# Running part of the deferred layer-1 neighbour sums inside the main tile loop, through two staging buffers and extra turns of the PSUM slot sequence

A Trainium2 kernel in raw Bass, reviewed for correctness before it was run.

## The reference

~~~python
import numpy as np
import jax
import jax.numpy as jnp
def _softmax(x, axis=-1):
    return jax.nn.softmax(x, axis=axis)
def _gelu(x):
    return jax.nn.gelu(x, approximate=True)
def _silu(x):
    return jax.nn.silu(x)
def _sigmoid(x):
    return jax.nn.sigmoid(x)
def _layernorm(x, axis=-1, eps=1e-05):
    m = jnp.mean(x, axis=axis, keepdims=True)
    v = jnp.var(x, axis=axis, keepdims=True)
    return (x - m) / jnp.sqrt(v + eps)
def _scatter_add(tgt, idx, src, axis=0):
    return tgt.at[idx].add(src)
def _segment_sum(src, seg, n):
    return jax.ops.segment_sum(src, seg, n)
kernel_name = 'mk_gnn_resnorm_d2_gnn_r8_638852'
def setup_inputs(seed: int=0):
    np.random.seed(seed)
    _w = jnp.asarray
    def _rec_inputs():
        import jax
        import jax.numpy as jnp
        _gk = jax.random.key(seed)
        x = -0.000202 + 1 * jax.random.normal(jax.random.fold_in(_gk, 1), (6250, 128), jnp.float32)
        src = jax.random.randint(jax.random.fold_in(_gk, 2), (200000,), 0, 6250, jnp.int32)
        dst = jax.random.randint(jax.random.fold_in(_gk, 3), (200000,), 0, 6250, jnp.int32)
        _o = jnp.argsort(dst, stable=True)
        src = src[_o]
        dst = dst[_o]
        edge_type_200 = jax.random.randint(jax.random.fold_in(_gk, 13), (200000,), 0, 200, jnp.int32)
        return (x, src, dst, edge_type_200)
    x, src, dst, edge_type_200 = _rec_inputs()
    def _L0_gnn_setup():
        import jax, jax.numpy as jnp
        import numpy as np
        N, E, D, R = (6250, 100000, 128, 200)
        key = jax.random.key(seed)
        ks = jax.random.split(key, 8)
        h = jax.random.normal(ks[0], (N, D), jnp.float32)
        emb_rel = jax.random.normal(ks[1], (R, D), jnp.float32)
        loop_weight = jax.random.normal(ks[2], (D, D), jnp.float32) * 0.05
        attn_fc_w = jax.random.normal(ks[3], (D, 3 * D), jnp.float32) * 0.05
        attn_fc2_w = jax.random.normal(ks[4], (1, D), jnp.float32) * 0.05
        src = jax.random.randint(ks[5], (E,), 0, N)
        dst = jax.random.randint(ks[6], (E,), 0, N)
        etype = jax.random.randint(ks[7], (E,), 0, R)
        return {'h': h, 'emb_rel': emb_rel, 'loop_weight': loop_weight, 'attn_fc_w': attn_fc_w, 'attn_fc2_w': attn_fc2_w, 'src': src, 'dst': dst, 'etype': etype}
    _L0_gnn_all = _L0_gnn_setup()
    _L0_gnn_in = {k: v for k, v in _L0_gnn_all.items() if k in ('emb_rel', 'loop_weight', 'attn_fc_w', 'attn_fc2_w')}
    del _L0_gnn_all
    def _L1_gnn_setup():
        import jax, jax.numpy as jnp
        import numpy as np
        N_NODES = 12500
        N_EDGES = 80000
        N_RELS = 200
        D = 128
        RRELU_SLOPE = (1.0 / 8.0 + 1.0 / 3.0) / 2.0
        def rrelu(x):
            return jnp.where(x >= 0, x, x * RRELU_SLOPE)
        def _layer(h, e_h, src, dst, iso_mask, norm, W_r, W_sl, W_el):
            self_msg = jnp.where(iso_mask[:, None], h @ W_el, h @ W_sl)
            msg = (e_h + h[src]) @ W_r
            agg = jax.ops.segment_sum(msg, dst, num_segments=h.shape[0])
            return rrelu(agg * norm + self_msg)
        key = jax.random.key(seed)
        ks = jax.random.split(key, 12)
        inp = {'ent_embed': jax.random.normal(ks[0], (N_NODES, D), dtype=jnp.float32), 'rel_embed': jax.random.normal(ks[1], (N_RELS, D), dtype=jnp.float32), 'norm': jax.random.uniform(ks[2], (N_NODES, 1), dtype=jnp.float32), 'src': jax.random.randint(ks[3], (N_EDGES,), 0, N_NODES), 'dst': jax.random.randint(ks[4], (N_EDGES,), 0, N_NODES), 'rel_id': jax.random.randint(ks[5], (N_EDGES,), 0, N_RELS)}
        scale = 1.0 / np.sqrt(D)
        for i, name in enumerate(['W_r1', 'W_sl1', 'W_el1', 'W_r2', 'W_sl2', 'W_el2']):
            inp[name] = jax.random.uniform(ks[6 + i], (D, D), dtype=jnp.float32, minval=-scale, maxval=scale)
        return inp
    _L1_gnn_all = _L1_gnn_setup()
    _L1_gnn_in = {k: v for k, v in _L1_gnn_all.items() if k in ('rel_embed', 'W_r1', 'W_sl1', 'W_el1', 'W_r2', 'W_sl2', 'W_el2')}
    del _L1_gnn_all
    return {'x': x, 'src': src, 'dst': dst, 'edge_type_200': edge_type_200, 'L0_gnn_emb_rel': _L0_gnn_in['emb_rel'], 'L0_gnn_loop_weight': _L0_gnn_in['loop_weight'], 'L0_gnn_attn_fc_w': _L0_gnn_in['attn_fc_w'], 'L0_gnn_attn_fc2_w': _L0_gnn_in['attn_fc2_w'], 'L1_gnn_rel_embed': _L1_gnn_in['rel_embed'], 'L1_gnn_W_r1': _L1_gnn_in['W_r1'], 'L1_gnn_W_sl1': _L1_gnn_in['W_sl1'], 'L1_gnn_W_el1': _L1_gnn_in['W_el1'], 'L1_gnn_W_r2': _L1_gnn_in['W_r2'], 'L1_gnn_W_sl2': _L1_gnn_in['W_sl2'], 'L1_gnn_W_el2': _L1_gnn_in['W_el2']}
def reference(x, src, dst, edge_type_200, L0_gnn_emb_rel, L0_gnn_loop_weight, L0_gnn_attn_fc_w, L0_gnn_attn_fc2_w, L1_gnn_rel_embed, L1_gnn_W_r1, L1_gnn_W_sl1, L1_gnn_W_el1, L1_gnn_W_r2, L1_gnn_W_sl2, L1_gnn_W_el2):
    import jax
    import jax.numpy as jnp
    def _L0_gnn_ref(h, emb_rel, loop_weight, attn_fc_w, attn_fc2_w, src, dst, etype):
        import jax, jax.numpy as jnp
        import numpy as np
        N, E, D, R = (6250, 100000, 128, 200)
        num_nodes = h.shape[0]
        Ws, Wd, Wr = jnp.split(attn_fc_w, 3, axis=1)
        hs = h[src]
        a = hs @ Ws.T + h[dst] @ Wd.T + emb_rel[etype] @ Wr.T
        e = jax.nn.leaky_relu((a @ attn_fc2_w.T)[:, 0], 0.01)
        m = jax.ops.segment_max(e, dst, num_segments=num_nodes)
        w = jnp.exp(e - m[dst])
        denom = jax.ops.segment_sum(w, dst, num_segments=num_nodes)
        alpha = w / denom[dst]
        agg = jax.ops.segment_sum(alpha[:, None] * hs, dst, num_segments=num_nodes)
        deg = jax.ops.segment_sum(jnp.ones_like(e), dst, num_segments=num_nodes)
        agg = jnp.where(deg[:, None] > 0, agg, h)
        return agg + h @ loop_weight
    def _L1_gnn_ref(ent_embed, rel_embed, norm, src, dst, rel_id, W_r1, W_sl1, W_el1, W_r2, W_sl2, W_el2):
        import jax, jax.numpy as jnp
        import numpy as np
        N_NODES = 12500
        N_EDGES = 80000
        N_RELS = 200
        D = 128
        RRELU_SLOPE = (1.0 / 8.0 + 1.0 / 3.0) / 2.0
        def rrelu(x):
            return jnp.where(x >= 0, x, x * RRELU_SLOPE)
        def _layer(h, e_h, src, dst, iso_mask, norm, W_r, W_sl, W_el):
            self_msg = jnp.where(iso_mask[:, None], h @ W_el, h @ W_sl)
            msg = (e_h + h[src]) @ W_r
            agg = jax.ops.segment_sum(msg, dst, num_segments=h.shape[0])
            return rrelu(agg * norm + self_msg)
        num_nodes = ent_embed.shape[0]
        e_h = rel_embed[rel_id]
        in_deg = jax.ops.segment_sum(jnp.ones_like(dst), dst, num_segments=num_nodes)
        iso_mask = in_deg == 0
        h = ent_embed
        for W_r, W_sl, W_el in [(W_r1, W_sl1, W_el1), (W_r2, W_sl2, W_el2)]:
            h = _layer(h, e_h, src, dst, iso_mask, norm, W_r, W_sl, W_el)
        return h
    deg = jnp.maximum(jax.ops.segment_sum(jnp.ones(dst.shape, jnp.float32), dst, num_segments=6250), 1.0)
    deg_isqrt = deg ** (-0.5)
    x = _layernorm(x + _L0_gnn_ref(x, L0_gnn_emb_rel, L0_gnn_loop_weight, L0_gnn_attn_fc_w, L0_gnn_attn_fc2_w, src, dst, edge_type_200), axis=-1)
    x = _layernorm(x + _L1_gnn_ref(x, L1_gnn_rel_embed, deg_isqrt[:, None], src, dst, edge_type_200, L1_gnn_W_r1, L1_gnn_W_sl1, L1_gnn_W_el1, L1_gnn_W_r2, L1_gnn_W_sl2, L1_gnn_W_el2), axis=-1)
    return x
_drawn_inputs = setup_inputs
def setup_inputs(seed=0):
    import zlib
    import numpy as np
    out = dict(_drawn_inputs(seed))
    spreads = {}
    factors = {}
    for name, (base, spread) in spreads.items():
        noise = np.random.default_rng([zlib.crc32(name.encode()), seed]).standard_normal(out[name].shape)
        drawn = base * np.exp(spread * noise) if base else spread * noise
        out[name] = jnp.asarray(drawn.astype(out[name].dtype))
    for name, factor in factors.items():
        out[name] = (out[name] * factor).astype(out[name].dtype)
    return out
~~~

## The kernel before

This version passed the check below.

Parts that the change does not touch are left out, as marked.

~~~python
from contextlib import ExitStack, contextmanager
import concourse.bass as bass
from concourse import mybir
F32 = mybir.dt.float32
BF16 = mybir.dt.bfloat16
I32 = mybir.dt.int32
I16 = mybir.dt.int16
ALU = mybir.AluOpType
ACT = mybir.ActivationFunctionType
AX = mybir.AxisListType.X
P = 128
N, D, R, E = 6250, 128, 200, 200000
R2 = R - P
TN = 125
NT = N // TN
PAIRS = NT // 2
C = 33
HC = C // 2
WIN = C * P
GRAN = 32
EP = 125
EW = E // EP
NS = EW // GRAN
HW = 132
CUTS = ((0, 112), (112, EP))
G = 5
KG = N // G
TG = TN // G
GC = 2
GW = GC * P // GRAN
GB = 128
NGB = -(-KG // GB)
KGP = NGB * GB
HI = NT
CW = G * HI
GROUPS = (4, 4, 4, 4, 3, 3, 3)
JB = max(GROUPS)
BT = len(GROUPS)
GROUP_AT = [sum(GROUPS[:j_]) for j_ in range(BT)]
BCH = JB * GC
HGR = 32
NHG = KGP // HGR
HNODES = HGR * G
XP = 25
NXP = NT // XP
QB = 4
QK = 4
QW = WIN // (QB * QK)
RING = 12
BIG = 1e30
SHIFT = 128.0
NBK = 2
RD = 4
HS = HI + 2
HH = HS // 2
ND3 = 3 * D
SLOPE = (1.0 / 8.0 + 1.0 / 3.0) / 2.0
EPS = 1e-5
NBMAX = -(-E // WIN)
PADW = -(-(NBMAX * WIN) // P) - E // P + 1
PAD = P * PADW
NODST = 16383.0
GRP = 4
NG = -(-C // GRP)
TGRP = 8
NTG = -(-C // TGRP)
L0_LINKS = 37
PIECES = []
for t_ in range(NT - 1):
    for h_ in range(t_ + 1, HI, HH):
        PIECES.append((0, t_, h_, min(h_ + HH, HI)))
LOWER = len(PIECES)
for t_ in range(NT):
    PIECES += [(1, t_, 0, HH), (1, t_, HH, HS)]
PIECES_TO = []
for m_, (k_, t_, h_, e_) in enumerate(PIECES):
    if e_ == (HI if k_ == 0 else HS):
        PIECES_TO.append(m_ + 1)
assert EP * EW == E and NS * GRAN == EW and NT * TN == N and KG * G == N and TG * G == TN and sum(GROUPS) == TG and JB <= 4
assert QB * QK * QW == WIN and QW % C == 0 and CW <= 256 and NXP * XP == NT and NBMAX * WIN <= E + PAD
SEQ = {}
# ... lines 82 to 91 left out
        SEQ["turned", 1] = len(SEQ)
        for b_ in range(NGB):
            SEQ["idx", b_] = len(SEQ)
    for j_ in range(BT):
        SEQ["cnt", t_, j_] = len(SEQ)
        if 1 <= t_ < NT - 1 and j_ == 2:
            SEQ["types", t_ + 1] = len(SEQ)
        if 1 <= t_ < NT - 1 and j_ == 3:
            SEQ["turned", t_ + 1] = len(SEQ)
class Chain:
    def __init__(self, eng, sem, passed):
        self.passed = passed
        self.eng, self.sem, self.base, self.count = eng, sem, 0, 0
    def link(self, ins):
        ins.then_inc(self.sem, 1)
        self.count += 1
        self.eng.wait_ge(self.sem, self.base + self.count)
    def link_alone(self, ins):
        self.link(ins)
        self.eng.nop().then_inc(self.passed, 1)
    @contextmanager
    def turns(self, turn, each, turns):
# ... lines 114 to 118 left out
def build(nc, x, src, dst, etype, emb_rel, loop_w, fc_w, fc2_w, rel_emb, W_r, W_sl, W_el, out):
    ctx = ExitStack()
    with ctx:
        def sb(name, shape, dt=F32):
            return ctx.enter_context(nc.sbuf_tensor(name, shape, dt))
        def sem(name):
            return ctx.enter_context(nc.semaphore(name))
        def dram(name, shape, dt):
            return nc.dram_tensor(name, shape, dt, kind="Internal").ap()
# ... lines 128 to 136 left out
        AW = 46464
# ... lines 138 to 158 left out
        ROWS_AT = at_[0]
        rows = carve([P, 2, C, HW])
        hot = carve([P, RING, P])
        HOTB_AT = at_[0]
        hotb = carve([P, C, P], BF16)
        toh = carve([P, C, R], BF16)
        LIST_AT = at_[0]
        dB = carve([P, WIN], I16)
        eB = carve([P, WIN], I16)
        tohT0 = carve([P, WIN], BF16)
        drow = carve([P, QK, QW])
        AT_AT = at_[0]
        AT = carve([P, HI, TN], BF16)
        OHM_AT = at_[0]
        ohm = carve([P, 2, BCH, CW], BF16)
        ohl = carve([P, 2, BCH, P], BF16)
        ctb = carve([P, 2, 2, TN], BF16)
        yr = carve([P, 2, D])
        hotT, tohT1 = dB.bitcast(BF16), eB.bitcast(BF16)
        here(0)
        xs = carve([P, NT, HW])
        dall = carve([P, EW], I32)
        wfc = carve([P, ND3])
        embr = carve([P, 2, D])
        relr = carve([P, 2, D])
        relT = carve([P, R])
        assert at_[0] <= 9600
        here(9600)
# ... lines 187 to 192 left out
        IDX_AT = 16000 - 2 * KGP
        SRC_AT = at_[0]
        srcl = carve([P, EW], I32)
        REC_AT = at_[0]
# ... lines 197 to 253 left out
        FS = sb("FS", [P, C])
        LS = sb("LS", [P, C])
# ... lines 256 to 261 left out
        M = sb("M", [P, C])
# ... lines 263 to 267 left out
        XY = sb("XY", [1, 2, P])
# ... lines 269 to 304 left out
        bank01 = [ctx.enter_context(nc.psum_tensor(f"bank{i}", [P, 512], F32)) for i in range(2)]
        pair = [ctx.enter_context(nc.psum_tensor(f"pair{i}", [P, 1024], F32)) for i in range(NBK)]
        bank67 = [ctx.enter_context(nc.psum_tensor(f"bank{i}", [P, 512], F32)) for i in (6, 7)]
# ... lines 308 to 313 left out
        S = {}
        spare = ("u_done th_ready th_ps cf_ready cf_ps z_ready w_ready wm acc_c fin pb ev oh hotT_ready hot_ready ct_done cte at_stored "
                 "dr_stored ld_dr dr_summed ld_wide self_used self_ps xT xTc relT_ps relT_c relW_ps relW_used deg_ps var recc_ready "
                 "recs_ready st_rec gath0 gath1 ld_w0 ld_w1 ld_xt0 ld_xt1 ld_xt2 x1_ready hT hTc nm h0 h1 r1 res_set hs_ready pd "
                 "sum_read half_done ring0 ring1 ring2 ring3 ring4 h_ready var2 rs2 o_ready").split()
        def s(name):
            if name not in S:
                S[name] = s(spare.pop()) if name.startswith("g_") else sem(name)
            return S[name]
        def seq(*key):
            return SEQ[key]
        def slot(n):
            return bank[2 + 2 * (n % NBK)]
        def group_of(n, gi):
            return bank[2 + 2 * (n % NBK) + gi // 2][:, gi % 2 * CW:(gi % 2 + 1) * CW]
        def groups_of(n, w):
            two = pair[n % NBK]
            if w == 4:
                return two[:, :].rearrange("p (b f) -> p b f", b=2)[:, :, 0:2 * CW].rearrange("p b (d h) -> p h b d", h=HI)
            return two[:, 0:2 * CW].rearrange("p (d h) -> p h d", h=HI), two[:, 512:512 + CW].rearrange("p (d h) -> p h d", h=HI)
        def every(t, k):
# ... lines 335 to 370 left out
        ROWS_STORED = 16 * 2 * NXP
        def sp_fast(sp):
            def load_lists(t):
# ... lines 374 to 376 left out
                for a, w in ((src, srcw), (dst, dstw), (etype, etw)):
                    sp.dma_start(w[:, t % 2, :], a[bass.ds(first, WIN)].rearrange("(p c) -> p c", c=C)).then_inc(s("ld_w%d" % (t % 2)), 16)
                sp.dma_start(xt[0:TN, t % 3, :], x[t * TN:(t + 1) * TN]).then_inc(s("ld_xt%d" % (t % 3)), 16)
                return first
            def load_wide(t, first):
                if t >= 1:
                    sp.wait_ge(s("pb"), seq("dr", t - 1, QK - 1) + 1)
                for a, w in ((d16, dB), (e16, eB)):
                    sp.dma_start(w[:], a[bass.ds(first, WIN)].partition_broadcast(P)).then_inc(s("ld_wide"), 16)
            def reshape_terms(t):
                sp.wait_ge(s("ev"), seq("dr", t, QK - 1) + 1)
                for b in range(QB):
                    sp.dma_start(drs[t % 2, :, b * QK * QW:(b + 1) * QK * QW], drow[GRAN * b:GRAN * b + 3].rearrange("p k w -> p (k w)"))\
# ... lines 390 to 393 left out
                sp.dma_start(drw[:], drs[t % 2].rearrange("j (p c) -> p j c", c=C)).then_inc(s("ld_dr"), 16)
            def store_counts(t):
                sp.wait_ge(s("ev"), seq("cnt", t, BT - 1) + 1)
                sp.dma_start(counts[t][:, 0:HI * TN], AT[:, :, :].rearrange("p h d -> p (h d)")).then_inc(s("at_stored"), 16)
                sp.wait_ge(s("ev"), seq("turned", t) + 1)
                sp.dma_start(counts[t][:, HI * TN:HS * TN], ctb[:, t % 2, :, :].rearrange("p h d -> p (h d)")).then_inc(s("at_stored"), 16)
            def store_x1(t):
                sp.wait_ge(s("x1_ready"), t + 1)
                sp.dma_start(x1d[t * TN:(t + 1) * TN], yr[0:TN, t % 2, :]).then_inc(s("x1_stored"), 16)
            def load_piece(m):
                k, t, h0, h1 = PIECES[m]
                sp.wait_ge(s("at_stored"), 32 * (t + 1))
                if m >= RD:
                    sp.wait_ge(s("piece_done"), m - RD + 1)
                sp.dma_start(ring[:, m % RD, 0:h1 - h0, :].rearrange("p h d -> p (h d)"), counts[t][:, h0 * TN:h1 * TN])\
                    .then_inc(s("ring%d" % (m % RD)), 16)
            sp.wait_ge(s("pad_ready"), 1)
            sp.dma_start(rec[E // GRAN:E // GRAN + 6], agg2[0:6, 0, 0:2 * GRAN]).then_inc(s("st_rec"), 16)
            f0 = load_lists(0)
# ... lines 413 to 415 left out
            load_wide(1, f1)
            reshape_terms(0)
            sp.wait_ge(s("recs_ready"), 1)
            for a, b in CUTS:
                sp.dma_start(rec[0:E // GRAN].rearrange("(p j) r -> p j r", p=EP)[a:b], recs[a:b]).then_inc(s("st_rec"), 16)
            for t in range(NT):
                if t + 2 < NT:
                    f2 = load_lists(t + 2)
                    load_wide(t + 2, f2)
                if t + 1 < NT:
                    reshape_terms(t + 1)
                else:
                    for m in range(RD):
                        load_piece(m)
                if t < NT - 1:
                    store_x1(t)
                store_counts(t)
            store_x1(NT - 1)
            for m in range(RD, len(PIECES)):
# ... lines 435 to 452 left out
        def pool_fast(pool):
# ... lines 454 to 485 left out
            for j in range(4):
                pool.wait_ge(s("out%d" % j), 16 * len(range(j, NT, 4)))
        def act_shared(act):
            for d_, s_ in ((w2[:], fc2_w.rearrange("a k -> k a")), (wfc[:], fc_w),
# ... lines 490 to 498 left out
        def act_evac(act, n, o, i):
            act.wait_ge(s("pb"), n + 1)
            act.activation(o, i, ACT.Copy).then_inc(s("ev"), 1)
        def act_fast(act):
            def terms(t):
# ... lines 504 to 511 left out
            def types(t):
                n = seq("turned", t)
                b_ = slot(n)
                act.wait_ge(s("pb"), n + 1)
                if t >= 2:
                    act.wait_ge(s("at_stored"), 32 * (t - 1))
                    act.wait_ge(s("pd0"), t - 1)
                act.activation(ctb[:, t % 2, 0, :], b_[:, 0:TN], ACT.Copy)
                act.activation(ctb[0:R2, t % 2, 1, :], b_[0:R2, P:P + TN], ACT.Copy).then_inc(s("ev"), 1)
            def batch(t, j):
                if j == 0 and t >= 1:
                    act.wait_ge(s("at_stored"), 32 * t)
                    act.wait_ge(s("pd0"), t)
                n = seq("cnt", t, j)
                d0, w = GROUP_AT[j] * G, GROUPS[j]
                if w == 4:
                    act_evac(act, n, AT[:, :, d0:d0 + w * G].rearrange("p h (b d) -> p h b d", b=2), groups_of(n, w))
                else:
                    two, one = groups_of(n, w)
                    act.wait_ge(s("pb"), n + 1)
                    act.activation(AT[:, :, d0:d0 + 2 * G], two, ACT.Copy)
                    act.activation(AT[:, :, d0 + 2 * G:d0 + 3 * G], one, ACT.Copy).then_inc(s("ev"), 1)
            def self_in(t):
                act.wait_ge(s("xT"), t + 1)
                act.activation(nT[:, 0, 0:TN], bank[1][:, 0:TN], ACT.Copy).then_inc(s("xTc"), 1)
            def roots(t):
                act.wait_ge(s("var"), t + 1)
                act.activation(nv[0:TN, 1, :], nv[0:TN, 0, :], ACT.Sqrt).then_inc(s("rs1"), 1)
            def node_t(n):
                act.wait_ge(s("hT"), n + 1)
                if n < NT:
                    act.activation(nT[:, 1, 0:TN], bank[6][:, ND3:ND3 + TN], ACT.Copy).then_inc(s("hTc"), 1)
                else:
                    act.activation(nT[:, n % 2, 0:TN], bank[n % 2][:, 0:TN], ACT.Copy).then_inc(s("hTc"), 1)
            def node_a(k, t):
                n = k * NT + t
                b_ = bank[6] if k == 0 else bank[2 + n % 2]
                act.wait_ge(s("nm"), n + 1)
                act.activation(hs[k][0:TN, t, 0:D], b_[0:TN, 2 * D:ND3], ACT.Copy).then_inc(s("h0"), 1)
                if n >= 2:
                    act.wait_ge(s("res_set"), n - 1)
                act.activation(slt[0:TN, n % 2, :], b_[0:TN, D:2 * D], ACT.Copy, scale=niso[0:TN, t:t + 1]).then_inc(s("h0"), 1)
            def node_b(k, t):
                n = k * NT + t
                act.wait_ge(s("r1"), n + 1)
                act.activation(hs[k][0:TN, t, D:2 * D], tmp[0:TN, n % 2, :], ACT.Copy).then_inc(s("h1"), 1)
            act.wait_ge(s("relT_ps"), 1)
            act.activation(relT[:], bank[2][:, 0:R], ACT.Copy).then_inc(s("relT_c"), 1)
# ... lines 560 to 563 left out
            for t in range(NT):
# ... lines 565 to 570 left out
                        batch(t, j)
                act.wait_ge(s("z_ready"), t + 1)
                act.activation(wexp[:, 0:C], z[:, 0:C], ACT.Exp).then_inc(s("w_ready"), 1)
                act.wait_ge(s("w_ready"), t + 1)
                for c in range(C):
                    n = t * C + c
                    if n >= RING:
                        act.wait_ge(s("acc_c"), n - RING + 1)
                    act.activation(hot[:, n % RING, :], hotb[:, c, :], ACT.Copy, scale=wexp[:, c:c + 1]).then_inc(s("wm"), 1)
                if t + 1 < NT:
                    terms(t + 1)
                if t == 0:
                    roots(0)
                    types_in(1)
                    types(1)
                    for b in range(NGB):
                        n = seq("idx", b)
                        act_evac(act, n, idx[:, b * GB:(b + 1) * GB, :], slot(n)[:, :].rearrange("p (m g) -> p g m", g=GB))
                    for j in range(BT):
                        batch(0, j)
                    node_t(0)
                    node_a(0, 0)
                elif t < NT - 1:
                    for j in range(3):
                        batch(t, j)
                    roots(t)
                    types_in(t + 1)
                    batch(t, 3)
                    types(t + 1)
                    for j in range(4, BT - 1):
                        batch(t, j)
                    node_t(t)
                    batch(t, BT - 1)
                    node_a(0, t)
                else:
                    roots(t)
                    node_t(t)
                    node_a(0, t)
            node_b(0, NT - 1)
            node_t(NT)
            for t in range(NT):
                if t + 1 < NT:
# ... lines 613 to 618 left out
        def pe_shared(pe):
            pe.wait_ge(s("ld_att"), 16 * 5)
            pe.matmul(bank[0][:, 0:ND3], w2[:, 0:1].broadcast_to([P, P]), wfc[:], start=True, stop=True).then_inc(s("vb_ps"), 1)
            pe.matmul(bank[1][:, 0:1], wfc[:, D:2 * D], w2[:, 0:1], start=True, stop=True).then_inc(s("vd_ps"), 1)
            pe.wait_ge(s("hist_ready"), 1)
# ... lines 624 to 631 left out
        def pe_fast(pe):
# ... lines 633 to 639 left out
            def self_out(t):
                pe.wait_ge(s("xTc"), t + 1)
                pe.matmul(bank[1][0:TN, P:P + D + 1], nT[:, 0, 0:TN], wlp[:, 0:D + 1], start=True, stop=True).then_inc(s("self_ps"), 1)
            def before(n):
                if n >= NBK:
                    pe.wait_ge(s("ev"), n - NBK + 1)
                return slot(n)
            def terms(t):
                pe.wait_ge(s("hotT_ready"), t + 1)
                for k in range(QK):
                    n = seq("dr", t, k)
                    b_ = before(n)
                    for b in range(QB):
# ... lines 653 to 656 left out
                        r = pe.matmul(o, Zr[0:R2, 1, 0:3], tohT1[0:R2, cs], start=False, stop=True)
                    r.then_inc(s("pb"), 1)
            def types_in(t):
                n = seq("types", t)
                b_ = before(n)
                pe.wait_ge(s("hot_ready"), t + 1)
                for c in range(C):
                    r = pe.matmul(b_[0:TN, 0:R], hotb[:, c, 0:TN], toh[:, c, :], start=(c == 0), stop=(c == C - 1))
                r.then_inc(s("pb"), 1)
            def types(t):
                n = seq("turned", t)
                b_ = before(n)
                pe.wait_ge(s("ev"), seq("types", t) + 1)
                pe.matmul(b_[:, 0:TN], ctd[0:TN, 0:P], identb[0:TN, 0:TN], start=True, stop=True)
                pe.matmul(b_[0:R2, P:P + TN], ctd[0:TN, P:R], identb[0:TN, 0:TN], start=True, stop=True).then_inc(s("pb"), 1)
            def degree(t):
                pe.wait_ge(s("ev"), seq("turned", t) + 1)
                o = sums[0:TN, D + 2:D + 3]
                pe.matmul(o, ctb[:, t % 2, 0, :], onesb[:, 0:1], start=True, stop=False)
                pe.matmul(o, ctb[0:R2, t % 2, 1, :], onesb[0:R2, 0:1], start=False, stop=True)
            def batch(t, j):
                pe.wait_ge(s("oh"), BT * t + j + 1)
                sl = (BT * t + j) % 2
                n = seq("cnt", t, j)
                before(n)
                for gi in range(GROUPS[j]):
                    for c in range(GC):
                        r = pe.matmul(group_of(n, gi), ohl[:, sl, gi * GC + c, :], ohm[:, sl, gi * GC + c, :],
                                      start=(c == 0), stop=(c == GC - 1))
                r.then_inc(s("pb"), 1)
            def x1_in(t):
                pe.wait_ge(s("x1_ready"), t + 1)
                if t >= 1:
                    pe.wait_ge(s("row_read"), t)
                pe.transpose(bank[6][:, ND3:ND3 + TN], yr[0:TN, t % 2, :], ident[0:TN, 0:TN]).then_inc(s("hT"), 1)
            def x1_node(t):
                pe.wait_ge(s("hTc"), t + 1)
                pe.matmul(bank[6][0:TN, 0:ND3], nT[:, 1, 0:TN], wall[:, 0, :], start=True, stop=True).then_inc(s("nm"), 1)
            def row(t):
                pe.wait_ge(s("ev"), seq("cnt", t, BT - 1) + 1)
                pe.wait_ge(s("h0"), 2 * t + 2)
                pe.wait_ge(s("hs_ready"), t + 1)
                o = bank[6][0:TN, 0:ND3]
                for h in range(t + 1):
# ... lines 701 to 708 left out
            for k in range(2):
                pe.matmul(bank[4 + k][:, 0:D], relT[:, 0:P], wall[:, k, 2 * D:ND3], start=True, stop=True)
                pe.matmul(bank[4 + k][0:R2, D:2 * D], relT[:, P:R], wall[:, k, 2 * D:ND3], start=True, stop=True).then_inc(s("relW_ps"), 1)
            pe.wait_ge(s("relW_used"), 1)
            terms(0)
            types_in(0)
            types(0)
            for t in range(NT):
# ... lines 717 to 744 left out
                if t == 0:
                    types_in(1)
                    types(1)
                    for b in range(NGB):
# ... lines 749 to 751 left out
                        for m in range(2 * GC):
                            r = pe.transpose(b_[:, m * P:(m + 1) * P], recc[:, b % 2, m // GC, (m % GC) * P:(m % GC + 1) * P], ident[:])
                        r.then_inc(s("pb"), 1)
                    for j in range(BT):
                        batch(0, j)
                    x1_in(0)
                    x1_node(0)
                elif t < NT - 1:
                    for j in range(3):
                        batch(t, j)
                    types_in(t + 1)
                    batch(t, 3)
                    types(t + 1)
                    for j in range(4, BT - 1):
                        batch(t, j)
                    x1_in(t)
                    batch(t, BT - 1)
                    x1_node(t)
            pe.wait_ge(s("ev"), len(SEQ))
            pe.wait_ge(s("self_used"), NT)
            def node_t(t):
                n = NT + t
                pe.wait_ge(s("h_ready"), t + 1)
                pe.transpose(bank[n % 2][:, 0:TN], h1r[0:TN, t % 4, :], ident[0:TN, 0:TN]).then_inc(s("hT"), 1)
            def node_m(t):
                n = NT + t
                pe.wait_ge(s("hTc"), n + 1)
                if t >= 2:
                    pe.wait_ge(s("r1"), n - 1)
                    pe.wait_ge(s("h0"), 2 * (n - 1))
                pe.matmul(bank[2 + n % 2][0:TN, 0:ND3], nT[:, n % 2, 0:TN], wall[:, 1, :], start=True, stop=True).then_inc(s("nm"), 1)
            AMID = {2: (node_t, NT - 3), 3: (node_m, NT - 4), 6: (node_t, NT - 2), 7: (node_m, NT - 3),
                    10: (node_t, NT - 1), 11: (node_m, NT - 2), 15: (node_m, NT - 1)}
            for m, (k, t, h0, h1) in enumerate(PIECES):
                job = t if k == 0 else NT - 1 + t
                first = t + 1 if k == 0 else 0
                last = HI if k == 0 else HS
                o = bank[4 + job % 2][0:TN, 0:ND3]
                if h0 == first and job >= 2:
                    pe.wait_ge(s("sum_read"), job - 1)
                pe.wait_ge(s("ring%d" % (m % RD)), 16 * (m // RD + 1))
                for h in range(h0, h1):
                    if k == 0 and t == 0:
                        if h == 26:
                            x1_in(NT - 1)
                        if h == 34:
                            x1_node(NT - 1)
                        if h == NT - 1:
                            pe.wait_ge(s("hs_ready"), NT)
                    if k == 1 and t == 0:
                        if h in AMID:
                            step, tile = AMID[h]
                            step(tile)
                        if h < HI:
                            pe.wait_ge(s("hs_ready"), NT + h + 1)
                    if h < HI:
                        r = pe.matmul(o, ring[0:TN, m % RD, h - h0, :], hs[k][0:TN, h, :], start=(h == first), stop=(h == last - 1))
# ... lines 809 to 819 left out
        def dve_shared(v, link):
# ... lines 821 to 901 left out
            link(v.tensor_reduce(okf[0:1, 0:1], tst[0:1, 2, 0:NT], AX, ALU.add))
            v.nop().then_inc(s("bad_ready"), 1)
            v.wait_ge(s("bad_ps"), 1)
            link(v.tensor_reduce(okf[0:1, 1:2], bank[2][0:1, 128:130], AX, ALU.add))
            link(v.tensor_tensor(okf[0:1, 2:3], okf[0:1, 0:1], okf[0:1, 1:2], ALU.add))
            v.tensor_scalar(ok_i[:], okf[0:1, 2:3], 0.0, None, ALU.is_equal).then_inc(s("ok_ready"), 1)
        def dve_fast(v, link):
            for k in range(2):
                v.wait_ge(s("relW_ps"), k + 1)
                for h, n_ in ((0, P), (1, R2)):
# ... lines 912 to 916 left out
                    link(v.tensor_tensor(parts[2], tmp[0:n_, h, :], parts[1], ALU.subtract))
            v.nop().then_inc(s("relW_used"), 1)
            v.wait_ge(s("consts"), 2)
            v.tensor_copy(identb[:], ident[:])
# ... lines 921 to 955 left out
            def prepare_edges(t):
# ... lines 957 to 961 left out
                if t >= 1:
                    v.wait_ge(s("wm"), C * t)
                    v.wait_ge(s("pb"), seq("types", t - 1) + 1)
                paired(hotb, dl2, C)
                paired(toh, et2, C).then_inc(s("hot_ready"), 1)
# ... lines 967 to 973 left out
            def weights(t):
# ... lines 975 to 979 left out
                link(v.tensor_tensor_scan(lf[:], Kx[:, 0:C], u[:], 0.0, ALU.add, ALU.max))
                v.tensor_tensor_scan(lm_in[:, ::-1], Kx[:, C:0:-1], lf[:, ::-1], 0.0, ALU.add, ALU.max).then_inc(s("th_ready"), 1)
                v.scalar_tensor_tensor(le[:], u[:], 0.01, u[:], ALU.mult, ALU.max)
                if 1 <= t < NT - 1:
# ... lines 984 to 1017 left out
            def node_in(k, t):
                n = k * NT + t
                b_ = bank[6] if k == 0 else bank[2 + n % 2]
                v.wait_ge(s("nm"), n + 1)
                v.wait_ge(s("h0"), 2 * n + 2)
                v.scalar_tensor_tensor(acc[0:TN, t, :], b_[0:TN, 0:D], iso[0:TN, t:t + 1], slt[0:TN, n % 2, :], ALU.mult, ALU.add)\
                    .then_inc(s("res_set"), 1)
                if n >= 2:
                    v.wait_ge(s("hs_ready"), n - 1)
                v.tensor_tensor(tmp[0:TN, n % 2, :], b_[0:TN, 2 * D:ND3], hs[k][0:TN, t, 0:D], ALU.subtract).then_inc(s("r1"), 1)
            def node_out(k, t):
                n = k * NT + t
                v.wait_ge(s("h1"), n + 1)
                v.tensor_tensor(hs[k][0:TN, t, 2 * D:ND3], tmp[0:TN, n % 2, :], hs[k][0:TN, t, D:2 * D], ALU.subtract)\
                    .then_inc(s("hs_ready"), 1)
            def row_sum(t):
                v.wait_ge(s("pd0"), t + 1)
                v.wait_ge(s("res_set"), t + 1)
                a, n_ = acc[0:TN, t, :], norm[0:TN, t:t + 1]
                link(v.scalar_tensor_tensor(a, bank[6][0:TN, 0:D], n_, a, ALU.mult, ALU.add))
                link(v.scalar_tensor_tensor(a, bank[6][0:TN, D:2 * D], n_, a, ALU.mult, ALU.add))
                v.scalar_tensor_tensor(a, bank[6][0:TN, 2 * D:ND3], n_, a, ALU.mult, ALU.add).then_inc(s("row_read"), 1)
            def batch(t, j):
                n = BT * t + j
                if j == 0:
                    for kind in range(2):
                        r = v.tensor_copy(idx2[:, t % 2, kind, :].rearrange("p (g c t) -> p g c t", c=GC, t=2),
                                          idx[:, t * TG:(t + 1) * TG, kind * GC:(kind + 1) * GC][:, :, :, None].broadcast_to([P, TG, GC, 2]))
                    link(r)
                if n >= 2:
                    v.wait_ge(s("pb"), seq("cnt", (n - 2) // BT, (n - 2) % BT) + 1)
                c0, n_ = GROUP_AT[j] * GC * 2, GROUPS[j] * GC
                for kind, o in ((0, ohm), (1, ohl)):
# ... lines 1051 to 1073 left out
            for t in range(NT):
                more = t + 1 < NT
                if not more:
                    node_in(0, t - 1)
                    node_out(0, t - 1)
                    for j in range(2):
                        batch(t, j)
                    row_sum(t - 1)
                    for j in range(2, BT):
                        batch(t, j)
                weights(t)
                if more:
                    prepare_wide(t + 1)
                if t == 0:
                    finalize(0)
                    prepare_edges(1)
                    for b in range(NGB):
                        v.wait_ge(s("ld_rec%d" % b), 16)
                        if b >= 2:
                            v.wait_ge(s("pb"), seq("idx", b - 2) + 1)
                        for m in range(2):
                            w = recw[:, b, :, m * GRAN:(m + 1) * GRAN]
                            o = recc[:, b % 2, m, :].rearrange("p (j r) -> p j r", r=GRAN)
                            r = v.tensor_scalar(o, w, kcol[:, b:b + 1], None, ALU.subtract) if m == 0 else v.tensor_copy(o, w)
                        r.then_inc(s("recc_ready"), 1)
                    v.wait_ge(s("ev"), seq("idx", NGB - 1) + 1)
                    for j in range(BT):
                        batch(0, j)
                    normalise(0)
                elif more:
                    for j in range(2):
                        batch(t, j)
                    prepare_edges(t + 1)
                    batch(t, 2)
                    finalize(t)
                    batch(t, 3)
                    normalise(t)
                    batch(t, 4)
                    row_sum(t - 1)
                    for j in range(5, BT):
                        batch(t, j)
                else:
                    finalize(t)
                    normalise(t)
                if more:
                    terms(t + 1)
            node_in(0, NT - 1)
            node_out(0, NT - 1)
            def layer_sum(job, t, o):
                b_, n_ = bank[4 + job % 2], norm[0:TN, t:t + 1]
                v.wait_ge(s("piece_done"), PIECES_TO[job])
                link(v.scalar_tensor_tensor(o, b_[0:TN, 0:D], n_, acc[0:TN, t, :], ALU.mult, ALU.add))
                link(v.scalar_tensor_tensor(o, b_[0:TN, D:2 * D], n_, o, ALU.mult, ALU.add))
                v.scalar_tensor_tensor(o, b_[0:TN, 2 * D:ND3], n_, o, ALU.mult, ALU.add).then_inc(s("sum_read"), 1)
                v.wait_ge(s("sum_read"), job + 1)
            for t in range(NT + 3):
                if t < NT:
# ... lines 1131 to 1133 left out
                    if t < NT - 1:
                        if t == 2:
                            row_sum(NT - 1)
                        layer_sum(t, t, o)
                        v.scalar_tensor_tensor(o, o, SLOPE, o, ALU.mult, ALU.max).then_inc(s("h_ready"), 1)
                    else:
                        v.wait_ge(s("row_read"), NT)
                        v.scalar_tensor_tensor(o, acc[0:TN, t, :], SLOPE, acc[0:TN, t, :], ALU.mult, ALU.max).then_inc(s("h_ready"), 1)
                        v.wait_ge(s("h_ready"), NT)
                if t >= 3:
# ... lines 1144 to 1150 left out
            for t in range(NT):
# ... lines 1152 to 1162 left out
                link(v.bn_aggr(mv[0:TN, t, :], stat[0:TN, :]))
                v.nop().then_inc(s("var2"), 1)
                if t >= 1:
                    normalised(t - 1)
# ... lines 1167 to 1201 left out
        g_mrun = carve([P, NT])
        def g_tile(t_, i):
            return t_[:, bass.ds(i, 1), :].rearrange("p a f -> p (a f)")
        def sp_general(sp):
# ... lines 1206 to 1257 left out
        def act_general(act):
# ... lines 1259 to 1290 left out
            act.activation(rstd[0:TN], mv[0:TN, :, 1], ACT.Sqrt, bias=epst[0:TN, 0:1]).then_inc(s("rs"), 1)
            act.activation(norm[0:TN], degs[0:TN], ACT.Sqrt).then_inc(s("rs"), 1)
            nodes(1)
            nodes(2)
            act.wait_ge(s("g_var"), 3)
            act.activation(rstd[0:TN], mv[0:TN, :, 1], ACT.Sqrt, bias=epst[0:TN, 0:1]).then_inc(s("rs"), 1)
        def pe_general(pe):
# ... lines 1298 to 1362 left out
            for k in (1, 2):
# ... lines 1364 to 1371 left out
                with pe.Fori(0, NT) as i:
# ... lines 1373 to 1376 left out
                    pe.sem_clear(s("g_fs"))
                    pe.matmul(bank[6][0:TN, 0:D], g_sT[:, 0:TN], wall[:, k - 1, 2 * D:ND3], start=True, stop=True).then_inc(s("g_fo"), 1)
        def dve_general(v):
            gc = [0]
# ... lines 1381 to 1399 left out
            link(v.memset(g_ssd[:], 0.0))
            v.nop().then_inc(s("g_start"), 1)
            v.wait_ge(s("g_pads"), 3)
            link(v.tensor_copy(g_iota[:], g_iota_i[:]))
# ... lines 1404 to 1412 left out
            link(v.tensor_scalar(g_vrb[:], ones[:], g_v3[:, 2:3], None, ALU.mult))
            v.nop().then_inc(s("g_vr"), 1)
            v.wait_ge(s("g_v3"), 3)
            link(v.tensor_copy(g_rrow[:], bank[6][:, 0:R]))
# ... lines 1417 to 1423 left out
            v.wait_ge(s("g_nd"), NT)
            v.tensor_reduce(g_small[:, 0:1], g_ssd[:, :, 0], AX, ALU.min).then_inc(s("g_low"), 1)
            v.tensor_reduce(g_small[0:1, 3:4], g_rrow[0:1, :], AX, ALU.min)
            v.wait_ge(s("g_low_ps"), 1)
# ... lines 1428 to 1436 left out
            turn_over()
            v.nop().then_inc(s("g_freec"), 1)
            with v.Fori(0, NT) as i:
                one = bass.ds(i, 1)
                link(v.memset(g_cacc[:], 0.0))
                turn_over()
                with v.Fori(0, NBMAX) as b:
# ... lines 1444 to 1450 left out
                    link(r)
                    v.nop().then_inc(s("g_mask"), 1)
                    v.wait_ge(s("g_c"), 1)
                    link(v.tensor_tensor(g_cacc[:], g_cacc[:], bank[4][:, 0:R], ALU.add))
                    turn_over("c")
                    v.nop().then_inc(s("g_freec"), 1)
                link(v.tensor_reduce(fin[:, 1:2], g_cacc[:], AX, ALU.add))
                v.tensor_scalar(niso[:, one], fin[:, 1:2], 0.0, None, ALU.is_gt)
                v.tensor_scalar(iso[:, one], fin[:, 1:2], 0.0, None, ALU.is_equal)
                link(v.tensor_scalar(degs[:, one], fin[:, 1:2], 1.0, None, ALU.max))
                v.nop().then_inc(s("g_cc"), 1)
                v.wait_ge(s("g_ed"), 1)
                turn_over("ed")
            v.memset(g_mrun[:], 0.0)
            link(v.memset(g_acc[:], 0.0))
            turn_over()
            v.nop().then_inc(s("g_free0"), 1)
            with v.Fori(0, NBMAX) as b:
                v.wait_ge(s("g_win"), 48)
                v.sem_clear(s("g_win"))
                v.nop().then_inc(s("g_go"), 1)
                link(v.tensor_copy(LS[:], etw[:, 0, :]))
                for c in range(C):
# ... lines 1474 to 1477 left out
                v.wait_ge(s("g_gath0"), (b + 1) * (16 * C))
                v.nop().then_inc(s("dve_passed"), 1)
                link(v.tensor_tensor(u[:], g_rows[:, :, D], g_rv[:], ALU.add))
                v.tensor_scalar(g_up[:, 0:C], u[:], low, 1.0, ALU.subtract, ALU.add).then_inc(s("g_up"), 1)
# ... lines 1482 to 1484 left out
                with v.Fori(0, NT) as i:
# ... lines 1486 to 1491 left out
                    link(r)
                    v.nop().then_inc(s("g_mask"), 1)
                    for g in range(NG):
                        w = min(GRP, C - g * GRP)
                        v.wait_ge(s("g_mt"), (g * GRP + w - 1) // TGRP + 1)
                        v.wait_ge(s("g_u"), g + 1)
                        v.tensor_tensor_reduce(g_hot[:, g * GRP:g * GRP + w, :], g_hotT[:, g * GRP:g * GRP + w, :],
                                               bank[6 + g % 2][:, 0:w * P].rearrange("p (c e) -> p c e", e=P), 1.0, 0.0,
                                               ALU.mult, ALU.max, g_gmax[:, g:g + 1]).then_inc(s("g_mx"), 1)
                    v.wait_ge(s("g_mx"), NG)
                    def max_of(o, top):
# ... lines 1503 to 1513 left out
                    link(v.tensor_copy(g_bm3[:, 2, :], r2))
                    v.nop().then_inc(s("g_bm"), 1)
                    link(v.tensor_tensor(z[:, C:C + 1], mold, bm1, ALU.subtract))
                    v.wait_ge(s("g_lk"), 1)
# ... lines 1518 to 1664 left out
_INS = ['x', 'src', 'dst', 'edge_type_200', 'L0_gnn_emb_rel', 'L0_gnn_loop_weight', 'L0_gnn_attn_fc_w', 'L0_gnn_attn_fc2_w',
        'L1_gnn_rel_embed', 'L1_gnn_W_r1', 'L1_gnn_W_sl1', 'L1_gnn_W_el1', 'L1_gnn_W_r2', 'L1_gnn_W_sl2', 'L1_gnn_W_el2']
def kernel(**inputs):
# ... lines 1668 to 1673 left out
    for name in _INS:
        v = _np.ascontiguousarray(inputs[name])
        arrays[f"in_{name}_dram"] = v
        a[name] = nc.dram_tensor(f"in_{name}_dram", v.shape, _mybir.dt.from_np(v.dtype), kind="ExternalInput").ap()
    out = nc.dram_tensor("out_0_dram", (N, D), F32, kind="ExternalOutput").ap()
# ... lines 1679 to 1685 left out
~~~

## The change

After the main loop the kernel still owes every destination tile `r` the sum over source tiles above `r`, re-read from `counts` in DRAM. The change moves part of that work into iterations 12 to 48. A static plan (`STRETCH`, `DONE_TO`) picks a row and a range of source tiles that are already computed. SP loads the counts into `held_mid` or the still unused tail of `hs0`, PE accumulates them in a slot of the existing sequence, and DVE adds the result into `acc`. The closing pieces then start at `DONE_TO[t]`, so the tail phase gets shorter.

~~~diff
--- before.py
+++ after.py
@@ -64,11 +64,22 @@
 NG = -(-C // GRP)
 TGRP = 8
 NTG = -(-C // TGRP)
 L0_LINKS = 37
+SLEN = {"end": 20, "mid": 12}
+STRETCH, DONE_TO = {"end": {}, "mid": {}}, [t_ + 1 for t_ in range(NT)]
+for t_ in range(12, NT - 1):
+    for kind_ in ("end", "mid"):
+        room = min(SLEN[kind_], (HI - 1 - t_) * ND3 // TN - 3) if kind_ == "end" else SLEN[kind_]
+        r_ = max(range(2, 34), key=lambda r: (min(room, t_ - DONE_TO[r]), -r))
+        n_ = min(room, t_ - DONE_TO[r_])
+        if n_ >= 5:
+            STRETCH[kind_][t_] = (r_, DONE_TO[r_], DONE_TO[r_] + n_)
+            DONE_TO[r_] += n_
+STRETCHES = {kind_: sorted(STRETCH[kind_]) for kind_ in STRETCH}
 PIECES = []
 for t_ in range(NT - 1):
-    for h_ in range(t_ + 1, HI, HH):
+    for h_ in range(DONE_TO[t_], HI, HH):
         PIECES.append((0, t_, h_, min(h_ + HH, HI)))
 LOWER = len(PIECES)
 for t_ in range(NT):
     PIECES += [(1, t_, 0, HH), (1, t_, HH, HS)]
@@ -97,8 +108,12 @@
         if 1 <= t_ < NT - 1 and j_ == 2:
             SEQ["types", t_ + 1] = len(SEQ)
         if 1 <= t_ < NT - 1 and j_ == 3:
             SEQ["turned", t_ + 1] = len(SEQ)
+        if j_ == 4 and t_ in STRETCH["mid"]:
+            SEQ["mid", t_] = len(SEQ)
+    if t_ in STRETCH["end"]:
+        SEQ["end", t_] = len(SEQ)
 class Chain:
     def __init__(self, eng, sem, passed):
         self.passed = passed
         self.eng, self.sem, self.base, self.count = eng, sem, 0, 0
@@ -173,8 +188,9 @@
         ohm = carve([P, 2, BCH, CW], BF16)
         ohl = carve([P, 2, BCH, P], BF16)
         ctb = carve([P, 2, 2, TN], BF16)
         yr = carve([P, 2, D])
+        held_mid = carve([P, SLEN["mid"], TN], BF16)
         hotT, tohT1 = dB.bitcast(BF16), eB.bitcast(BF16)
         here(0)
         xs = carve([P, NT, HW])
         dall = carve([P, EW], I32)
@@ -321,8 +337,13 @@
                 S[name] = s(spare.pop()) if name.startswith("g_") else sem(name)
             return S[name]
         def seq(*key):
             return SEQ[key]
+        def held(kind, n):
+            if kind == "mid":
+                return held_mid[:, 0:n, :]
+            flat = hs0.rearrange("p t f -> p (t f)")
+            return flat[:, NT * ND3 - n * TN:NT * ND3].rearrange("p (h d) -> p h d", d=TN)
         def slot(n):
             return bank[2 + 2 * (n % NBK)]
         def group_of(n, gi):
             return bank[2 + 2 * (n % NBK) + gi // 2][:, gi % 2 * CW:(gi % 2 + 1) * CW]
@@ -399,8 +420,15 @@
                 sp.dma_start(counts[t][:, HI * TN:HS * TN], ctb[:, t % 2, :, :].rearrange("p h d -> p (h d)")).then_inc(s("at_stored"), 16)
             def store_x1(t):
                 sp.wait_ge(s("x1_ready"), t + 1)
                 sp.dma_start(x1d[t * TN:(t + 1) * TN], yr[0:TN, t % 2, :]).then_inc(s("x1_stored"), 16)
+            def load_stretch(kind, t):
+                r, h0, h1 = STRETCH[kind][t]
+                e = STRETCHES[kind].index(t)
+                if e >= 1:
+                    sp.wait_ge(s("pb"), seq(kind, STRETCHES[kind][e - 1]) + 1)
+                sp.wait_ge(s("at_stored"), 32 * (r + 1))
+                sp.dma_start(held(kind, h1 - h0).rearrange("p h d -> p (h d)"), counts[r][:, h0 * TN:h1 * TN]).then_inc(s("ld_" + kind), 16)
             def load_piece(m):
                 k, t, h0, h1 = PIECES[m]
                 sp.wait_ge(s("at_stored"), 32 * (t + 1))
                 if m >= RD:
@@ -421,8 +449,11 @@
             for t in range(NT):
                 if t + 2 < NT:
                     f2 = load_lists(t + 2)
                     load_wide(t + 2, f2)
+                for kind in ("mid", "end"):
+                    if t in STRETCH[kind]:
+                        load_stretch(kind, t)
                 if t + 1 < NT:
                     reshape_terms(t + 1)
                 else:
                     for m in range(RD):
@@ -530,8 +561,12 @@
                     two, one = groups_of(n, w)
                     act.wait_ge(s("pb"), n + 1)
                     act.activation(AT[:, :, d0:d0 + 2 * G], two, ACT.Copy)
                     act.activation(AT[:, :, d0 + 2 * G:d0 + 3 * G], one, ACT.Copy).then_inc(s("ev"), 1)
+            def pass_on(kind, t):
+                act.wait_ge(s("ev"), seq(kind, t))
+                act.wait_ge(s("read_" + kind), STRETCHES[kind].index(t) + 1)
+                act.nop().then_inc(s("ev"), 1)
             def self_in(t):
                 act.wait_ge(s("xT"), t + 1)
                 act.activation(nT[:, 0, 0:TN], bank[1][:, 0:TN], ACT.Copy).then_inc(s("xTc"), 1)
             def roots(t):
@@ -576,8 +611,10 @@
                     n = t * C + c
                     if n >= RING:
                         act.wait_ge(s("acc_c"), n - RING + 1)
                     act.activation(hot[:, n % RING, :], hotb[:, c, :], ACT.Copy, scale=wexp[:, c:c + 1]).then_inc(s("wm"), 1)
+                if t - 1 in STRETCH["end"]:
+                    pass_on("end", t - 1)
                 if t + 1 < NT:
                     terms(t + 1)
                 if t == 0:
                     roots(0)
@@ -596,12 +633,14 @@
                     roots(t)
                     types_in(t + 1)
                     batch(t, 3)
                     types(t + 1)
-                    for j in range(4, BT - 1):
-                        batch(t, j)
+                    batch(t, 4)
+                    if t in STRETCH["mid"]:
+                        pass_on("mid", t)
+                    batch(t, 5)
                     node_t(t)
-                    batch(t, BT - 1)
+                    batch(t, 6)
                     node_a(0, t)
                 else:
                     roots(t)
                     node_t(t)
@@ -683,8 +722,18 @@
                     for c in range(GC):
                         r = pe.matmul(group_of(n, gi), ohl[:, sl, gi * GC + c, :], ohm[:, sl, gi * GC + c, :],
                                       start=(c == 0), stop=(c == GC - 1))
                 r.then_inc(s("pb"), 1)
+            def stretch(kind, t):
+                r_, h0, h1 = STRETCH[kind][t]
+                n = seq(kind, t)
+                b_ = before(n)
+                at = held(kind, h1 - h0)
+                pe.wait_ge(s("ld_" + kind), 16 * (STRETCHES[kind].index(t) + 1))
+                pe.wait_ge(s("hs_ready"), t)
+                for h in range(h0, h1):
+                    r = pe.matmul(b_[0:TN, 0:ND3], at[0:TN, h - h0, :], hs0[0:TN, h, :], start=(h == h0), stop=(h == h1 - 1))
+                r.then_inc(s("pb"), 1)
             def x1_in(t):
                 pe.wait_ge(s("x1_ready"), t + 1)
                 if t >= 1:
                     pe.wait_ge(s("row_read"), t)
@@ -761,13 +810,17 @@
                         batch(t, j)
                     types_in(t + 1)
                     batch(t, 3)
                     types(t + 1)
-                    for j in range(4, BT - 1):
-                        batch(t, j)
+                    batch(t, 4)
+                    if t in STRETCH["mid"]:
+                        stretch("mid", t)
+                    batch(t, 5)
                     x1_in(t)
-                    batch(t, BT - 1)
+                    batch(t, 6)
                     x1_node(t)
+                    if t in STRETCH["end"]:
+                        stretch("end", t)
             pe.wait_ge(s("ev"), len(SEQ))
             pe.wait_ge(s("self_used"), NT)
             def node_t(t):
                 n = NT + t
@@ -783,9 +836,9 @@
             AMID = {2: (node_t, NT - 3), 3: (node_m, NT - 4), 6: (node_t, NT - 2), 7: (node_m, NT - 3),
                     10: (node_t, NT - 1), 11: (node_m, NT - 2), 15: (node_m, NT - 1)}
             for m, (k, t, h0, h1) in enumerate(PIECES):
                 job = t if k == 0 else NT - 1 + t
-                first = t + 1 if k == 0 else 0
+                first = DONE_TO[t] if k == 0 else 0
                 last = HI if k == 0 else HS
                 o = bank[4 + job % 2][0:TN, 0:ND3]
                 if h0 == first and job >= 2:
                     pe.wait_ge(s("sum_read"), job - 1)
@@ -1036,8 +1089,16 @@
                 a, n_ = acc[0:TN, t, :], norm[0:TN, t:t + 1]
                 link(v.scalar_tensor_tensor(a, bank[6][0:TN, 0:D], n_, a, ALU.mult, ALU.add))
                 link(v.scalar_tensor_tensor(a, bank[6][0:TN, D:2 * D], n_, a, ALU.mult, ALU.add))
                 v.scalar_tensor_tensor(a, bank[6][0:TN, 2 * D:ND3], n_, a, ALU.mult, ALU.add).then_inc(s("row_read"), 1)
+            def stretch_sum(kind, t):
+                r_ = STRETCH[kind][t][0]
+                b_ = slot(seq(kind, t))
+                v.wait_ge(s("pb"), seq(kind, t) + 1)
+                a, n_ = acc[0:TN, r_, :], norm[0:TN, r_:r_ + 1]
+                link(v.scalar_tensor_tensor(a, b_[0:TN, 0:D], n_, a, ALU.mult, ALU.add))
+                link(v.scalar_tensor_tensor(a, b_[0:TN, D:2 * D], n_, a, ALU.mult, ALU.add))
+                v.scalar_tensor_tensor(a, b_[0:TN, 2 * D:ND3], n_, a, ALU.mult, ALU.add).then_inc(s("read_" + kind), 1)
             def batch(t, j):
                 n = BT * t + j
                 if j == 0:
                     for kind in range(2):
@@ -1081,8 +1142,10 @@
                     row_sum(t - 1)
                     for j in range(2, BT):
                         batch(t, j)
                 weights(t)
+                if t - 1 in STRETCH["end"]:
+                    stretch_sum("end", t - 1)
                 if more:
                     prepare_wide(t + 1)
                 if t == 0:
                     finalize(0)
@@ -1109,10 +1172,12 @@
                     batch(t, 3)
                     normalise(t)
                     batch(t, 4)
                     row_sum(t - 1)
-                    for j in range(5, BT):
-                        batch(t, j)
+                    batch(t, 5)
+                    if t in STRETCH["mid"]:
+                        stretch_sum("mid", t)
+                    batch(t, 6)
                 else:
                     finalize(t)
                     normalise(t)
                 if more:
~~~

## The check

The check is the build for the chip, then a run in the instruction-level simulator with its race detector on. The run must end, and the outputs must be finite and agree with the reference within bounds. The ways it can end:

A. it passes
B. a data race: two accesses to the same memory (SBUF, PSUM or DRAM) that nothing orders, a PSUM bank conflict among them
C. a semaphore race: a wait that different increments can meet, or an increment or clear that is not ordered with a wait and can change what the wait sees
D. deadlock or hang: instructions wait on each other for ever, whether the build finds the cycle, the simulator stops, or the run times out
E. NaN or inf turns up in an output or on the way
F. wrong values: finite, but they differ from the reference by more than the check allows
G. a read of memory that was never written or still holds another tile's data, or an access out of bounds
H. the build refuses the kernel: no space, an operand or instruction that the hardware rules do not allow, or a check of the builder such as low-precision accumulation
I. the chip stops the program with an error

## The review, before the run

**`hs0` tail as staging (riskiest).** `held("end", n)` starts at element 19200 − 125n.
- With n = 20 it starts at 16700. At t = 41, the last t where the room is 20, tile 42 ends at 16512.
- At t = 42 to 46, n is at most 18, 15, 12, 9, 6. The starts are 16950, 17325, 17700, 18075, 18450, and tile t+1 ends at 16896, 17280, 17664, 18048, 18432.
- At t = 47 and 48 the room is 3 and 0, below 5, so there is no end stretch.

The load therefore never touches tiles up to t+1. Tile t+2 is first written after `nm` of `x1_node(t+2)`, which follows `stretch("end", t)` in PE order. The next load waits `pb` of the previous end stretch. The prelude tensors carved from word 0 that lie under the tail (`wfc`, `embr`, `relr`, `relT`) finish long before t = 12.

**`held_mid`.** It takes 12·125 bf16 = 750 words after `yr`. If `hs0` (9600) and `acc` (6400) come first, `ROWS_AT` is 16000. The listed carves then end at 45707, and at 46457 with the new one, against `AW = 46464`. It fits by 7 words, provided `carve` adds no padding; those lines are not shown.

**Data being read.** `hs_ready >= t` covers tiles 0..t−1, and the plan keeps `h1 <= t`. `node_out` waits `h1` and follows `node_in`, which waits `h0`, so all three parts are written. `counts[r]` is guarded by `at_stored >= 32*(r+1)` with r ≤ t−6. ACT's `batch(t, 0)` waits `at_stored` 32·t, so at most one tile's stores are in flight and the count is unambiguous.

**Slot sequence.** Each SEQ key needs one `pb` and one `ev`, in the same order on PE and ACT.
- PE runs cnt4, mid, cnt5, cnt6, end, then the next iteration's dr.
- ACT runs `batch(t,4)`, `pass_on("mid")`, `batch 5`, `batch 6`, then `pass_on("end", t)` in iteration t+1 before `terms(t+2)`.
- Iteration 49 evacuates its batches early, but "end" 48 does not exist, so nothing is out of order.
- The closing wait on `len(SEQ)` is met.

`pass_on` first waits `ev >= seq`, so the nop's increment cannot overtake an activation's. It then waits `read_*`, so slot n+2 is not overwritten while DVE reads it. The output is 384 columns in one bank, with `start` on the first matmul only.

**Deadlock.** With mid at n, cnt6 at n+2 needs `ev >= n+1`. That needs DVE `stretch_sum` after `batch(t,5)`, whose own wait is on cnt3. With end at n, the second dr slot needs `pass_on` after ACT's 33 hot writes. Those need `acc_c`, so PE must run its accumulations before `terms`. The old code required the same, since dr 2 already waited on an evacuation that follows the hot writes. SP's new waits are on events of earlier iterations.

**`acc` updates.** The first two adds are linked. The last goes through `read_*`, ACT `ev`, PE `before`, `pb`, and back to DVE. Mid(t) followed by end(t) on one row is ordered because end waits `ev >= n_mid+2`. `row_sum(r)` comes at least five iterations earlier. The last stretches reach `layer_sum` through `ev >= len(SEQ)` and `piece_done`.

**Coverage.** `row(r)` does 0..r, the stretches do r+1..`DONE_TO`−1, and the pieces do the rest. At t = 12 end takes row 2, tiles 3..11, and mid takes row 3, tiles 4..11. `first = DONE_TO[t]` matches the piece list. Every row keeps a piece ending at HI, so `PIECES_TO` holds. Rows 0 and 1, and so the four preloaded pieces, are unchanged.

**Shapes, numerics, semaphores.** Operands match `row`: 125×125 bf16 against 125×384. Splitting fp32 sums is harmless. Four semaphores are added; `ld_*` counts 16 per load, with one load in flight per kind.

Least trusted: the `hs0` tail reuse together with the arena bound, since the carving lines are hidden.

A 0.85, B 0.04, C 0.02, D 0.03, E 0.01, F 0.02, G 0.01, H 0.02, I 0.00
Forecast: A.

## The result

The version passed the check. It also gave the right result on a Trainium2 chip.

## An earlier try

An earlier version of this change failed with a semaphore race:

~~~text
SemaphoreRace: Activation (I-9824) increments semaphore 124:ev from 183 to 184 and is not ordered after PE (I-18402)'s wait for it >= 183, which can be met by Activation (I-9822) (incremented it to 183) and also by this update: on hardware the wait may pass after either.
~~~

From that version to this one:

~~~diff
--- before.py
+++ after.py
@@ -557,18 +557,19 @@
                 d0, w = GROUP_AT[j] * G, GROUPS[j]
                 if w == 4:
                     act_evac(act, n, AT[:, :, d0:d0 + w * G].rearrange("p h (b d) -> p h b d", b=2), groups_of(n, w))
                 else:
                     two, one = groups_of(n, w)
                     act.wait_ge(s("pb"), n + 1)
                     act.activation(AT[:, :, d0:d0 + 2 * G], two, ACT.Copy)
                     act.activation(AT[:, :, d0 + 2 * G:d0 + 3 * G], one, ACT.Copy).then_inc(s("ev"), 1)
             def pass_on(kind, t):
+                act.wait_ge(s("ev"), seq(kind, t))
                 act.wait_ge(s("read_" + kind), STRETCHES[kind].index(t) + 1)
                 act.nop().then_inc(s("ev"), 1)
             def self_in(t):
                 act.wait_ge(s("xT"), t + 1)
                 act.activation(nT[:, 0, 0:TN], bank[1][:, 0:TN], ACT.Copy).then_inc(s("xTc"), 1)
             def roots(t):
                 act.wait_ge(s("var"), t + 1)
                 act.activation(nv[0:TN, 1, :], nv[0:TN, 0, :], ACT.Sqrt).then_inc(s("rs1"), 1)
             def node_t(n):
~~~

## Why

**The `ev` count, which decided the earlier try.** `ev` is one plain count for the slot sequence. `before(n)` waits `ev >= n - NBK + 1` with `NBK = 2`, so any increment may meet it.

Let mid have index n. ACT runs `batch(t, 4)`, then `pass_on("mid", t)`, then `batch(t, 5)`. `GROUPS[4]` is 3, so batch 4 ends in an activation that takes `ev` to n. The nop takes it to n + 1. On PE, cnt 5 at n + 1 reuses the slot of cnt 4 at n - 1 and waits `ev >= n`.

The nop is not an activation. The Trainium skill's page "PSUM — Partial Sum Buffer" states that the sequencer runs a nop once earlier instructions are dispatched, not completed. The wait on `read_mid` does not help. PE's mid matmuls wait only `ev >= n - 1`, so DVE can finish mid's sum while cnt 4 is still being evacuated.

Without a further wait, the nop's increment could meet cnt 5's wait. PE would then overwrite a slot that ACT is still reading. The earlier try failed with exactly such a report: an ACT update from 183 to 184 that can also meet PE's wait for 183. The two ACT instructions are I-9822 and I-9824. That fits activation, wait, nop at a mid stretch; for an end stretch, 33 hot writes would lie between. This assignment is inferred.

The only change from that try is `act.wait_ge(s("ev"), seq(kind, t))`. It holds the nop until every earlier slot has been counted, and the version passes.

**The stretch slot itself.** DVE reads it in `stretch_sum` and raises `read_mid`. `pass_on` waits for that, and cnt 6 at n + 2 waits `ev >= n + 1`. If `pass_on("mid", t)` stood after `batch(t, 5)`, that batch's evacuation would raise `ev` to n + 1 instead, and that wait would no longer hold cnt 6 until the sum is read; what would be left is cnt 6's wait on `oh`, for DVE's later `batch(t, 6)` (not run).

**No cycle.** In code order DVE runs `batch(t, 5)`, `stretch_sum("mid", t)`, `batch(t, 6)`. PE runs mid, cnt 5, `x1_in(t)`, cnt 6. PE's cnt 6 waits for ACT's nop, ACT for DVE's sum, and DVE for PE's mid, which lies before all of these.

**The `hs0` tail.** The space past tile t is (49 - t)·384 elements, and 384 = 3·125 + 9, so the `- 3` leaves tile t + 1 free too. At t = 46, n is 6, the start is 18450 and tile 47 ends at 18432.

The order on PE would protect tile t + 1 even without that slack, by this reading (not run). `stretch("end", t)` waits for its load and stands before `x1_node(t + 1)`, whose `nm` releases the writers of that tile. The next load waits for the previous end stretch through `pb`.

**Coverage and `acc`.** `n_` is at most `t - DONE_TO[r_]`, and `hs_ready >= t` covers tiles 0 to t - 1. The piece list and `first` both start at `DONE_TO[t]`. If `first` had stayed `t + 1`, no matmul of a shortened job would start its group and the wait on `sum_read` would be skipped (not run). End of the same trip waits `ev >= n + 2`, so it follows mid's last add into `acc`.

**Not settled.** The carving lines, the start of `SEQ` and some ACT, PE and DVE lines are left out. That the arena holds `held_mid` rests on the pass. No run isolates the `hs0` reuse.

## On a chip

The kernel gave the right result on a Trainium2 chip, but one right run does not by itself prove an ordering. The PSUM page, as used above, makes the earlier try's early nop possible on hardware; whether that try would have gone wrong there is not shown. For the passing version the ordering rests on the `ev` wait in the code and on the race detector's pass.

## The review in hindsight

The forecast was right. The deciding step was "`pass_on` first waits `ev >= seq`, so the nop's increment cannot overtake an activation's." The earlier try shows that this line separates a semaphore race from a pass.

One point is about emphasis and is not an error. The review placed least trust in the `hs0` tail and the arena bound and gave the semaphore race 0.02. The only failure on record is on `ev`. The review also did not show why the wait on `read_*` alone falls short. That can be read from `before(n)`: PE's mid stretch waits only for the slot two places back, so DVE's mid sum does not show that the slot directly before it has been evacuated.

The numbers for `hs0` hold. The review rested safety there on both the offset and the PE order; the order alone appears to be enough for tile t + 1.

The arena sum was rightly stated as conditional, and the pass supports the fit.

## What to carry to other kernels

When a slot's release moves to another engine and a nop passes the count on, check that the nop waits for the count of all earlier slots. By the PSUM page a nop's increment is by itself no sign that the engine instruction before it has completed. With a shared count, ask of each wait which other increment could bring it to that value. A wait on the new reader's semaphore need not cover the neighbouring slot.
